# A change to a kernel

A Trainium2 kernel in raw Bass. Each change is traced through the code before it is run; then its result is given, and at the end why.

## The inputs

From the reference program:

~~~python
kernel_name = 'mk_vit_tower_cls_d2_tok_img1024_r4_51289d'
~~~

The reference program's inputs, by name, type and shape:

~~~text
x: float32 [4, 1, 512, 256]
cls_tok: float32 [1, 1, 256]
L0_tok_w_qkv: float32 [768, 256]
L0_tok_b_qkv: float32 [768]
L0_tok_w_out: float32 [256, 256]
L0_tok_b_out: float32 [256]
L0_attn_wq_w: float32 [256, 256]
L0_attn_wq_b: float32 [256]
L0_attn_wk_w: float32 [256, 256]
L0_attn_wk_b: float32 [256]
L0_attn_wv_w: float32 [256, 256]
L0_attn_wv_b: float32 [256]
L0_attn_wo_w: float32 [256, 256]
L0_attn_wo_b: float32 [256]
L0_ffn_moe_router: float32 [256, 8]
L0_ffn_moe_w13: float32 [8, 256, 1024]
L0_ffn_moe_w2: float32 [8, 512, 256]
L1_attn_Wq: float32 [256, 256]
L1_attn_bq: float32 [256]
L1_attn_Wk: float32 [256, 256]
L1_attn_bk: float32 [256]
L1_attn_Wv: float32 [256, 256]
L1_attn_bv: float32 [256]
L1_attn_Wo: float32 [256, 256]
L1_attn_bo: float32 [256]
L1_ffn_gate_wi: float32 [256, 1024]
L1_ffn_gate_bi: float32 [1024]
L1_ffn_gate_wo: float32 [1024, 256]
L1_ffn_gate_bo: float32 [256]
L1_ffn_exp_wi: float32 [8, 256, 1024]
L1_ffn_exp_bi: float32 [8, 1024]
L1_ffn_exp_wo: float32 [8, 1024, 256]
L1_ffn_exp_bo: float32 [8, 256]
~~~

## The kernel

This version passes the check below. Parts that the changes do not touch are left out, as marked.

~~~python
from contextlib import ExitStack, contextmanager
import numpy as np
import concourse.bass as bass
from concourse import mybir
F32 = mybir.dt.float32
BF16 = mybir.dt.bfloat16
U32 = mybir.dt.uint32
I32 = mybir.dt.int32
ALU = mybir.AluOpType
ACT = mybir.ActivationFunctionType
AX_X = mybir.AxisListType.X
P = 128
B = 4
S = 512
D = 256
DC = D // P
NH = 16
HD = D // NH
NQ = S // P
NT = B * NQ
G = 4
HG = NH // G
STRIP = 32
# ... lines 24 to 33 left out
TILES = (2 * (NT * P + B) - E) // P + E
# ... lines 35 to 47 left out
class Chip:
    def __init__(self, nc, stack):
        self.nc, self.stack = nc, stack
# ... lines 51 to 54 left out
    def stage(self):
        with ExitStack() as st:
            yield st
        sems, self.stage_sems = self.stage_sems, []
        self.nc.clear_and_free_semaphores(sems)
        self.nc.all_engine_barrier()
    def fetch(self, eng, pairs):
        for dst, src in pairs:
            eng.dma_start(dst, src).then_inc(self.fetched, 16)
        self.fetches += len(pairs)
    def sbuf(self, stack, name, shape, dt):
        return stack.enter_context(self.nc.sbuf_tensor(name, shape, dt))
    def psum(self, stack, name, shape, dt=F32):
        return stack.enter_context(self.nc.psum_tensor(name, shape, dt))
    def sem(self, stack, name):
        sem = self.nc.alloc_semaphore(name)
# ... lines 71 to 78 stand in the diff
    c.mask_kq = c.sbuf(c.stack, "mask_kq", [P, P], BF16)
    c.pick_cls = c.sbuf(c.stack, "pick_cls", [B, B, P], F32)
    c.before = c.sbuf(c.stack, "before", [P, P], BF16)
    c.ones_bf = c.sbuf(c.stack, "ones_bf", [P, P], BF16)
    c.iota_e = c.sbuf(c.stack, "iota_e", [P, E], F32)
# ... lines 84 to 94 stand in the diff
                pool.memset(c.ident_bf[:, :], 0.0).then_inc(filled, 1)
                pool.memset(c.mask_qk[:, :], 0.0).then_inc(filled, 1)
                pool.memset(c.mask_kq[:, :], 0.0).then_inc(filled, 1)
                pool.memset(c.pick_cls[:, :, :], 0.0).then_inc(filled, 1)
                pool.wait_ge(filled, 5)
                for ident in (c.ident, c.ident_bf):
                    pool.affine_select(out=ident[:, :], in_=ident[:, :], compare_op=ALU.not_equal, fill=1.0,
                                       base=0, pattern=[[-1, P]], channel_multiplier=1).then_inc(filled, 1)
                pool.affine_select(out=c.mask_qk[:, :], in_=c.mask_qk[:, :], compare_op=ALU.is_ge, fill=MASKED,
                                   base=0, pattern=[[-1, P]], channel_multiplier=1).then_inc(filled, 1)
# ... lines 105 to 110 left out
                pool.memset(zeros[:, :, :], 0.0).then_inc(filled, 1)
# ... lines 112 to 126 left out
class Heads:
    def __init__(self, c, stack, tag, width, ahead):
        self.ahead = ahead
        if ahead > 1:
            self.parts = c.sbuf(stack, f"{tag}_parts", [P, SPLIT, 4, S + 1], BF16)
            self.va = c.sbuf(stack, f"{tag}_va", [P, B, G, NQ, HG, STRIP], F32)
# ... lines 133 to 141 left out
        rows = slice(at * HD, (at + n * times) * HD)
        src = parts[part:part + n].rearrange("i d h t -> (i d) h t")
        if times > 1:
            src = parts[part:part + 1].broadcast_to([times, HD, HG, dst.shape[2]])
        sp.dma_start(dst[rows, :, :], src).then_inc(loaded, 16)
        at += n * times
def load_queries(sp, c, b, g, q, loaded):
    load_parts(sp, q, c.qd[b, g], Q_RUNS, loaded)
def load_keys(sp, c, b, g, k, loaded):
    load_parts(sp, k, c.kd[k.shape[2]][b, g], K_RUNS, loaded)
# ... lines 152 to 158 stand in the diff
        full = c.sbuf(st, f"{tag}_full", [P, 2, S + 1], F32)
        rest = c.sbuf(st, f"{tag}_rest", [P, 2, S + 1], F32)
        parts = heads.parts
        lo, mid, hi = parts[:, 0], parts[:, 1], parts[:, 2]
        kcls = c.sbuf(st, f"{tag}_kcls", [P, DC, B], F32)
        va = heads.va
        if rope:
            cos, sin = rope
            turned = c.sbuf(st, f"{tag}_turned", [P, 2, S], F32)
            plain = c.sbuf(st, f"{tag}_plain", [P, 2, S], F32)
# ... lines 169 to 182 left out
        stored = heads.stored
        v_mm = c.sem(st, f"{tag}_v_mm")
        v_ok = c.sem(st, f"{tag}_v_ok")
        v_ones = c.sem(st, f"{tag}_v_ones")
        step_stores = STEP_STORES
        fetched = 16 * c.fetches
        block = st.enter_context(nc.Block())
        def span(k):
            return slice(0 if cls and k // 2 == 1 else 1, S + 1)
        @block.sync
        def _(sp):
            for i in range(4):
                sp.sem_inc(stored[i], 16)
            for b in range(B):
                for k in range(4):
                    which, gg = k // 2, k % 2
                    dst = (c.qd, c.kd[S + 1 if cls else S])[which]
                    sp.wait_ge(hi_ok, b * 4 + (k + 1))
                    sp.wait_ge(mid_ok, b * 4 + (k + 1))
                    sp.wait_ge(lo_ok, 2 + b * 4 + (k + 1))
# ... lines 203 to 214 stand in the diff
        def _(pe):
            pe.wait_ge(c.fetched, fetched)
            if cls:
                for gg in range(DC):
                    for ch in range(DC):
                        pe.matmul(ps_c[:, 0, gg * B:gg * B + B], w[:, ch, D + gg * P:D + gg * P + P],
                                  c.xt[:, ch, :, 0], start=ch == 0, stop=ch == DC - 1)
                for ch in range(DC):
                    mm = pe.matmul(ps_c[0:B, 1, 0:D], c.xt[:, ch, :, 0], w[:, ch, 2 * D:3 * D],
# ... lines 224 to 229 stand in the diff
                    for ch in range(DC):
                        mm = pe.matmul(ps[:, k % 2, :], w[:, ch, which * D + gg * P:which * D + gg * P + P],
                                       c.xt[:, ch, b, 1:S + 1], start=ch == 0, stop=ch == DC - 1)
                    if rope:
                        at = (3 + which) * D + gg * P
                        for ch in range(DC):
                            mm = pe.matmul(ps_rot[:, k % 2, :], w[:, ch, at:at + P],
                                           c.xt[:, ch, b, 1:S + 1], start=ch == 0, stop=ch == DC - 1)
                    mm.then_inc(qk_mm, 1)
                    pe.wait_ge(v_ok, b * NQ + (k + 1))
                    for ch in range(DC):
                        mm = pe.matmul(ps_v[:, k % 2, 0:D], c.xt[:, ch, b, 1 + k * P:1 + k * P + P],
                                       w[:, ch, 2 * D:3 * D], start=ch == 0, stop=ch == DC - 1)
                    mm.then_inc(v_mm, 1)
        @block.vector
        def _(dve):
# ... lines 246 to 250 left out
            if cls:
                dve.wait_ge(cls_mm, 1)
                for gg in range(DC):
                    dve.tensor_scalar(kcls[:, gg, :], ps_c[:, 0, gg * B:gg * B + B], qkb[:, gg, 1:2], None,
                                      ALU.add).then_inc(cls_done, 1)
                dve.tensor_tensor(c.vcls[:, :], ps_c[0:B, 1, 0:D], vb[0:B, :], ALU.add).then_inc(cls_done, 1)
                dve.wait_ge(cls_done, DC + 1)
            if rope:
                dve.tensor_scalar(cos[:, 0, :], cos[:, 0, :], QSCALE, None, ALU.mult).then_inc(tables, 1)
                dve.tensor_scalar(sin[:, 0, :], sin[:, 0, :], QSCALE, None, ALU.mult).then_inc(tables, 1)
                dve.wait_ge(tables, 2)
            per_image = 4 * turns + (2 if cls else 0)
            def split(b, k):
                dve.wait_ge(full_ok, b * 4 + (k + 3))
                dve.wait_ge(hi_ok, b * 4 + (k + 1))
                dve.wait_ge(lo_ok, b * 4 + (k + 1))
# ... lines 267 to 273 stand in the diff
                                  ps_v[:, k % 2, 0:D].rearrange("p (g h d) -> p g h d", g=G, d=HD),
                                  vb[:, :].rearrange("p (g h d) -> p g h d", g=G, d=HD), ALU.add).then_inc(v_ok, 1)
            def image(b, before):
                done = 0
                for k in range(4):
                    which, gg = k // 2, k % 2
                    dve.wait_ge(qk_mm, b * 4 + (k + 1))
                    dve.wait_ge(rest_ok, b * 4 + (k + 1))
                    dve.wait_ge(full_ok, b * 4 + (k + 1))
                    if cls and which == 1:
                        dve.tensor_copy(full[:, k % 2, 0:1], kcls[:, gg, bass.ds(b, 1)]).then_inc(turn_ok, 1)
                        done += 1
                    if rope:
                        dve.scalar_tensor_tensor(out=plain[:, k % 2, :], in0=ps[:, k % 2, :],
                                                 scalar=qkb[:, gg, which:which + 1], in1=cos[:, which, :],
                                                 op0=ALU.add, op1=ALU.mult).then_inc(turn_ok, 1)
                        dve.scalar_tensor_tensor(out=turned[:, k % 2, :], in0=ps_rot[:, k % 2, :],
                                                 scalar=qkb[:, gg, 2 + which:3 + which], in1=sin[:, which, :],
# ... lines 292 to 296 left out
                    else:
                        if cls and which == 1:
                            dve.wait_ge(turn_ok, b * per_image + done)
                        dve.tensor_scalar(full[:, k % 2, 1:], ps[:, k % 2, :], qkb[:, gg, which:which + 1],
# ... lines 301 to 303 left out
                    elif before:
# ... lines 305 to 310 left out
        def _(act):
            def second_part(b, k):
                act.wait_ge(rest_ok, b * 4 + (k + 3))
                act.activation(mid[:, k, span(k)], rest[:, k % 2, span(k)], ACT.Copy).then_inc(mid_ok, 1)
            def image(b, before):
                for k in range(4):
                    act.wait_ge(full_ok, b * 4 + (k + 3))
                    act.wait_ge(stored[k], b * step_stores + 16)
                    act.activation(hi[:, k, span(k)], full[:, k % 2, span(k)], ACT.Copy).then_inc(hi_ok, 1)
                    if k:
                        second_part(b, k - 1)
                    elif before:
                        second_part(b - 1, 3)
            image(0, False)
            with act.Fori(1, B) as b:
                image(b, True)
# ... lines 327 to 336 stand in the diff
                    pool.tensor_tensor(lo[:, k, span(k)], rest[:, k % 2, span(k)], mid[:, k, span(k)],
                                       ALU.subtract).then_inc(lo_ok, 1)
def attend(c, tag, causal, heads, clear=False, fetch=()):
    nc = c.nc
    k0 = 1 if causal else 0
    units = NQ * HG
    plan = FIRST_PASS[causal]
    with c.stage() as st:
        qs, ks, vs, va = heads.qs, heads.ks, heads.vs, heads.va
        et = c.sbuf(st, f"{tag}_et", [P, 2, HG, S], F32)
        pv_rows = c.sbuf(st, f"{tag}_pv_rows", [P, S], F32)
# ... lines 348 to 365 left out
        loaded, v_loaded = heads.loaded, heads.v_loaded
# ... lines 367 to 387 left out
        block = st.enter_context(nc.Block())
# ... lines 389 to 400 left out
        def _(sp):
            for s in range(B * G):
                b, g = s // G, s % G
                if s >= G:
                    sp.wait_ge(pv_mm, 2 + NQ * (s - G + 1))
                if s >= heads.ahead:
                    sp.wait_ge(heads.stored[g // 2], 16 + STEP_STORES * (b + 1))
                    load_queries(sp, c, b, g, qs[g], loaded[g])
                    sp.wait_ge(heads.stored[2 + g // 2], 16 + STEP_STORES * (b + 1))
                    load_keys(sp, c, b, g, ks[g], loaded[g])
                if clear and s == G:
                    for xs in c.xs.values():
                        sp.dma_start(xs.rearrange("(p r) d -> p (r d)", p=P).rearrange("p (n w) -> p n w", w=D),
                                     c.zeros[:, :, :].broadcast_to([P, TILES, D])).then_inc(c.xs_clear, 16)
            c.fetch(sp, fetch)
        @block.gpsimd
        def _(pool):
            for i in range(G):
                pool.memset(ks[i][PARTS * HD:P, :, :], 1.0).then_inc(ready, 1)
            pool.wait_ge(ready, G)
            for s in range(B * G):
                b, g = s // G, s % G
                if s >= G:
                    pool.wait_ge(pv_mm, 2 + NQ * (s - G + 1))
                pool.tensor_copy(vs[g][:, :, :], va[:, b, g, :, :, :].rearrange("p n h s -> p n (h s)")
                                 ).then_inc(v_loaded[g], 1)
        @block.tensor
        def _(pe):
# ... lines 429 to 450 left out
            def turn_neg(b, g):
                pe.wait_ge(neg_ok, b * G + (g + 2))
                if not (isinstance(b, int) and b == 0 and g == 0):
# ... lines 454 to 530 left out
        def _(act):
            def cls_exp(b, g):
                act.wait_ge(sc_ok, b * G + (g + 1))
                if not (isinstance(b, int) and b == 0 and g == 0):
                    act.wait_ge(fin_ok, b * G + g)
                act.activation(p_cls[:, g % 2, :], cls_score[:, :], ACT.Exp).then_inc(pcls_ok, 1)
            def neg_copy(b, g):
                act.wait_ge(nt_mm, b * G + (g + 1))
                for h in range(HG // 2):
                    act.activation(qs[g % G][PARTS * HD:P, h, :], neg_t[h * STRIP:h * STRIP + STRIP, :], ACT.Copy
                                   ).then_inc(nt_out, 1)
            def step(b, g, before, more, more2):
                for kt in range(NQ):
                    act.wait_ge(pv_mm, b * (G * NQ) + (g * NQ + kt + 1))
                    for pr in range(2):
                        act.wait_ge(st_mm, b * (G * 8) + (g * 8 + 2 * kt + pr + 1))
                        act.activation(et[:, kt % 2, 2 * pr:2 * pr + 2, q_from(kt):],
                                       ps_st[:, 2 * pr:2 * pr + 2, q_from(kt):], ACT.Exp).then_inc(exp_ok, 1)
                act.wait_ge(pv_mm, b * (G * NQ) + (g * NQ + NQ + 2))
                act.activation(pv_rows[:, :], ps_pv[:, :], ACT.Copy).then_inc(pv_out, 1)
                if more:
                    neg_copy(b, g + 1)
                if more and causal:
                    cls_exp(b, g + 1)
            act.sem_inc(exp_ok, 2)
            neg_copy(0, 0)
            if causal:
                cls_exp(0, 0)
            over_steps(act, step)
# ... lines 560 to 562 left out
        def _(dve):
            def maxima(b, g, units_now):
                for u in units_now:
                    qt = u // HG
                    if u == 0 and not (isinstance(b, int) and b == 0 and g == 0):
# ... lines 568 to 663 left out
def attend_top(c, tag, heads, w_in, w_out, gate, idx, weight, out):
# ... lines 665 to 677 left out
    w, qkb, vb = w_in
# ... lines 679 to 682 left out
    with c.stage() as st:
        qs, ks, vs = heads.qs, heads.ks, heads.vs
# ... lines 685 to 695 left out
        xt = c.sbuf(st, f"{tag}_next_xt", [P, DC, S], F32)
# ... lines 697 to 700 left out
        va = c.sbuf(st, f"{tag}_next_va", [P, 2, NH, STRIP], F32)
# ... lines 702 to 711 left out
        x_t = c.sbuf(st, "gate_x_t", [P, DC, P], F32)
# ... lines 713 to 729 left out
        loaded, v_loaded = heads.loaded, heads.v_loaded
# ... lines 731 to 789 left out
        v_ones = c.sem(st, f"{tag}_next_v_ones")
# ... lines 791 to 793 left out
        block = st.enter_context(nc.Block())
# ... lines 795 to 803 left out
        before, last = [], {}
# ... lines 805 to 817 left out
        for i in range(4):
            PROJECTED += [(f"quarter{i}", PE, 3.0), (f"first{i}", ACTE, 2.5), (f"rest{i}", POOL, 2.0)]
# ... lines 820 to 930 left out
        def _(sp):
            for b in range(B):
                if b:
                    for k in range(4):
# ... lines 935 to 937 left out
                        if k % 2:
                            sp.wait_ge(v_ok, 2 * (b - 1) + k // 2 + 1)
                            for t in range(2):
                                at = 1 + (k // 2 * 2 + t) * P
                                sp.dma_start(c.vp[b, :, at:at + P, :].rearrange("g p w -> p g w"),
                                             va[:, t, :, :].rearrange("p (g h) s -> p g (h s)", g=G)).then_inc(v_out, 16)
# ... lines 944 to 951 left out
                for g in range(G + 1):
                    if g < G:
                        if b:
                            sp.wait_ge(s_mm, PER_TILE * (NQ * b - 1) + 4 * g + 4)
                        if b or g >= heads.ahead:
# ... lines 957 to 968 left out
        def _(pe):
            def scores(U):
# ... lines 971 to 978 left out
                for h in range(HG):
                    lanes = slice(QS * h, QS * h + QS)
                    mine = slice(QS * j, QS * j + QS)
                    first = 0
                    if own + QS > S:
                        pe.matmul(ps[lanes, base - 1:base], q[0:PARTS * HD, h, mine], k[0:PARTS * HD, h, 0:1],
                                  start=True, stop=True)
                        first = 1
                    pe.matmul(ps[lanes, base:base + own - first], q[0:PARTS * HD, h, mine],
                              k[0:PARTS * HD, h, first:own], start=True, stop=True)
                    mm = pe.matmul(ps[lanes, base + own - first:base + own - first + QS], q[:, h, mine],
# ... lines 990 to 1033 left out
            def quarter(b, k):
# ... lines 1035 to 1038 left out
                for ch in range(DC):
                    mm = pe.matmul(ps_x[:, :], w[:, ch, at:at + P], xt[:, ch, :], start=ch == 0, stop=ch == DC - 1)
                mm.then_inc(qk_mm, 1)
            def value_tiles(b, i):
                if b == 1 and i == 0:
                    pe.wait_ge(v_ones, 3)
                bank_free(pe, f"values{i}", b)
                for t in range(2):
                    tile_at = (2 * i + t) * P
                    for ch in range(DC):
                        pe.matmul(ps_x[:, t * D:t * D + D], xt[:, ch, tile_at:tile_at + P], w[:, ch, 2 * D:3 * D],
                                  start=ch == 0, stop=False)
                    mm = pe.matmul(ps_x[:, t * D:t * D + D], ones[:, :], vb[0:1, :], start=False, stop=True)
# ... lines 1052 to 1077 left out
            def hidden(T, half):
# ... lines 1079 to 1085 left out
                for i in range(HALF):
                    f = HALF * half + i
                    for ch in range(DC):
                        mm = pe.matmul(out[:, i * P:i * P + r], gate_wi[:, ch, f * P:f * P + P],
                                       x_t[:, ch, 0:r], start=ch == 0, stop=ch == DC - 1)
# ... lines 1091 to 1140 left out
        def _(act):
# ... lines 1142 to 1172 left out
            def tiles_out(b, i):
# ... lines 1174 to 1176 left out
                act.activation(xt[:, :, 2 * i * P:2 * (i + 1) * P], ps_x[:, :].rearrange("p (c t) -> p c t", c=DC),
                               ACT.Copy).then_inc(xt_ok, 1)
            def first_part(b, k):
# ... lines 1180 to 1182 left out
                if k // 2:
                    act.activation(full[:, 0:1], c.kcls[:, k % 2, b:b + 1], ACT.Copy).then_inc(kcls_in, 1)
                    act.activation(full[:, 1:], ps_x[:, :], ACT.Identity, bias=qkb[:, k % 2, 1:2]).then_inc(full_ok, 1)
# ... lines 1186 to 1197 left out
            def value_tiles_out(b, i):
                n = 2 * (b - 1) + i
                act.wait_ge(v_mm, n + 1)
                if n == 0:
                    act.wait_ge(v_ones, 3)
                if n:
                    act.wait_ge(v_out, 16 * 2 * n)
                act.activation(va[:, :, :, 0:HD].rearrange("p t h d -> p (t h) d"),
# ... lines 1206 to 1219 left out
            def normed_out(T):
# ... lines 1221 to 1224 left out
                act.activation(x_t[:, :, 0:r], ps_x[:, 0:DC * P].rearrange("p (c t) -> p c t", c=DC)[:, :, 0:r],
# ... lines 1226 to 1253 left out
            def follow(k, half):
# ... lines 1255 to 1257 left out
                for i in range(4):
                    if (b := due(f"first{i}", k, half)) is not None:
# ... lines 1260 to 1376 left out
        def _(dve):
# ... lines 1378 to 1433 left out
            dve.memset(va[:, :, :, HD:HD + 1].rearrange("p t h s -> p (t h) s"), 1.0).then_inc(v_ones, 1)
            dve.memset(va[:, :, :, HD + 1:].rearrange("p t h s -> p (t h) s"), 0.0).then_inc(v_ones, 1)
            dve.memset(ones[:, :], 1.0).then_inc(v_ones, 1)
# ... lines 1437 to 1480 left out
def attend_out(c, tag, wo_dram, bo_dram, residual, cls, keep=None, fetch=()):
    nc = c.nc
    n_all = NT + 1
    tiles = NT + (1 if cls else 0)
    with c.stage() as st:
# ... lines 1486 to 1512 left out
        block = st.enter_context(nc.Block())
# ... lines 1514 to 1516 left out
        def _(sp):
            sp.dma_start(wo[:, :, :], wo_dram).then_inc(w_in, 16)
            sp.dma_start(bo[:, :], bo_dram.partition_broadcast(P)).then_inc(w_in, 16)
            c.fetch(sp, fetch)
# ... lines 1521 to 1557 left out
        def _(act):
            def ctx_copy(n):
                r = rows(n)
                act.wait_ge(t_mm, n + 1)
                if n >= 2:
                    act.wait_ge(o_mm, n - 1)
                act.activation(ctx_t[:, n % 2, :, 0:r],
                               ps_t[:, n % 2, 0:DC * P].rearrange("p (c t) -> p c t", c=DC)[:, :, 0:r],
                               ACT.Copy).then_inc(t_out, 1)
            def deviation(n):
                act.wait_ge(aggr_ok, n + 1)
                act.activation(std[:, n:n + 1], mv[:, n, 1:2], ACT.Sqrt, bias=eps[:, 0:1]).then_inc(std_ok, 1)
            def x_copy(n):
                act.wait_ge(x_mm, n + 1)
                src = ps_x[:, n % 2, 0:DC * P].rearrange("p (c t) -> p c t", c=DC)
                if n < NT:
                    at = 1 + (n % NQ) * P
                    act.activation(c.xt[:, :, n // NQ, at:at + P], src, ACT.Copy).then_inc(x_out, 1)
                else:
                    act.activation(c.xt[:, :, :, 0], src[:, :, 0:B], ACT.Copy).then_inc(x_out, 1)
            act.wait_ge(eps_ok, 1)
            for n in range(n_all + 3):
                if n < tiles:
                    ctx_copy(n)
                if 1 <= n <= n_all:
                    deviation(n - 1)
                if n >= 3:
                    x_copy(n - 3)
# ... lines 1586 to 1623 left out
def dispatch(c, tag, xn, idx):
    nc = c.nc
    n_all = NT + 1
    with c.stage() as st:
# ... lines 1628 to 1630 left out
        begin = c.sbuf(st, f"{tag}_begin", [P, E + 1], F32)
# ... lines 1632 to 1647 left out
        block = st.enter_context(nc.Block())
# ... lines 1649 to 1651 left out
        def _(dve):
# ... lines 1653 to 1674 left out
            then(dve.memset(begin[:, 0:1], 0.0))
            for e in range(E):
                then(dve.tensor_tensor(begin[:, e + 1:e + 2], begin[:, e:e + 1], tiles[:, e:e + 1], ALU.add))
            then(dve.scalar_tensor_tensor(
                out=slot_in[:, :, :], in0=begin[:, 0:E].rearrange("p (a e) -> p a e", a=1).broadcast_to([P, n_all, E]),
# ... lines 1680 to 1688 left out
            then(dve.tensor_tensor(past[:, :, :],
                                   c.iota_t[:, :].rearrange("p (t a) -> p t a", a=1).broadcast_to([P, TILES, E - 1]),
                                   begin[:, 1:E].rearrange("p (a e) -> p a e", a=1).broadcast_to([P, TILES, E - 1]),
# ... lines 1692 to 1694 left out
            dve.tensor_copy(c.used[:, :], begin[:, E:E + 1]).then_inc(row_ok, 1)
        @block.tensor
        def _(pe):
            pe.wait_ge(both_ok, 1)
            pe.matmul(ps_rank[:, 0:n_all * E], c.before[:, :], both[:, :, :], start=True, stop=True
                      ).then_inc(rank_mm, 1)
            pe.matmul(ps_total[:, 0:n_all * E], c.ones_bf[:, :], both[:, :, :], start=True, stop=True
                      ).then_inc(rank_mm, 1)
        @block.gpsimd
        def _(pool):
            pool.wait_ge(c.xs_clear, 16 * len(c.xs))
            pool.wait_ge(row_ok, 3)
            used = pool.value_load(c.used[0:1, 0:1], min_val=0, max_val=TILES)
            with pool.If(used > 0):
                for n in range(n_all):
                    for k in range(2):
                        pool.indirect_dma_start(
                            out=c.xs[tag][:, :], out_offset=bass.IndirectOffsetOnAxis(ap=c.row[:, k, n:n + 1], axis=0),
                            in_=xn[:, n, :], in_offset=None, bounds_check=TILES * P - 1, oob_is_err=False
                        ).then_inc(sent, 16)
                pool.wait_ge(sent, 16 * 2 * n_all)
def run_gated_experts(c, tag, w1, w2, hidden):
    nc = c.nc
    HC = hidden // P
    with c.stage() as st:
# ... lines 1720 to 1740 left out
        block = st.enter_context(nc.Block())
# ... lines 1742 to 1744 left out
        def _(sp):
# ... lines 1746 to 1758 left out
            for i in range(2, TILES + lag):
                if i < SURE_TILES + 2:
                    reload_rows(i)
                elif i < TILES:
# ... lines 1763 to 1767 left out
                elif j >= 0:
                    with sp.If(used > j):
                        store_y(j)
                    with sp.Else():
                        sp.dma_start(c.ys[tag][j * P:(j + 1) * P, :], c.zeros[:, 0, :]).then_inc(y_sent[j % 2], 16)
# ... lines 1773 to 1775 left out
        def _(pe):
# ... lines 1777 to 1784 left out
            def first(it, k, e):
# ... lines 1786 to 1806 left out
            def slot(it, k, e, more, more2):
                turn_hidden(it, k)
                if more:
                    first(it, k + 1, e[k + 1])
# ... lines 1811 to 1817 left out
            first(0, 0, owner(0, 0))
# ... lines 1819 to 1832 left out
        def _(act):
            def rows_copy(it, k):
                act.wait_ge(x_mm, it * 2 + (k + 1))
                if not (isinstance(it, int) and it * 2 + k < 2):
# ... lines 1837 to 1871 left out
        def _(dve):
            def combine(it, k):
                dve.wait_ge(h_mm, it * 2 + (k + 1))
                dve.wait_ge(gate_ok, it * 2 + (k + 1))
                if not (isinstance(it, int) and it * 2 + k < 2):
# ... lines 1877 to 1901 left out
def last_experts(c, tag, xn, idx, weight, w_in_dram, b_in_dram, w_out_dram, b_out_dram, out):
# ... lines 1903 to 1906 left out
    with c.stage() as st:
# ... lines 1908 to 1954 left out
        block = st.enter_context(nc.Block())
# ... lines 1956 to 1967 left out
        owner_f, tiles, begin = high[:, 0, 0:TILES], high[:, 1, 0:E], high[:, 1, E:2 * E + 1]
# ... lines 1969 to 1978 left out
        def _(sp):
# ... lines 1980 to 1982 left out
            with sp.If(hits > 0):
# ... lines 1984 to 1992 left out
                sp.dma_start(b2[:, :, :], b_out_dram.partition_broadcast(P)).then_inc(w_in, 16)
                lag = 3
                for i in range(TILES + lag):
# ... lines 1996 to 2000 left out
                    if j >= 0:
# ... lines 2002 to 2004 left out
                        with sp.Else():
                            sp.dma_start(c.ys[tag][j * P:(j + 1) * P, :], c.zeros[:, 0, :]).then_inc(y_sent[j % 2], 16)
# ... lines 2007 to 2017 left out
        def _(pe):
# ... lines 2019 to 2024 left out
            def first(it, k):
# ... lines 2026 to 2053 left out
            def slot(it, k, more, more2):
                turn_hidden(it, k)
                if more:
                    first(it, k + 1)
# ... lines 2058 to 2061 left out
            with pe.If(hits > 0):
# ... lines 2063 to 2071 left out
                first(0, 0)
# ... lines 2073 to 2080 left out
        def _(act):
            def rows_copy(it, k):
                act.wait_ge(x_mm, it * 2 + (k + 1))
                if not (isinstance(it, int) and it * 2 + k < 2):
# ... lines 2085 to 2153 left out
        def _(dve):
# ... lines 2155 to 2185 left out
            with dve.If(hits > 0):
# ... lines 2187 to 2208 left out
                then(dve.memset(begin[:, 0:1], 0.0))
                for e in range(E):
                    then(dve.tensor_tensor(begin[:, e + 1:e + 2], begin[:, e:e + 1], tiles[:, e:e + 1], ALU.add))
                then(dve.scalar_tensor_tensor(
                    out=slot_in[:, :, :], in0=begin[:, 0:E].rearrange("p (a e) -> p a e", a=1).broadcast_to([P, n_all, E]),
# ... lines 2214 to 2222 left out
                then(dve.tensor_tensor(past[:, :, :],
                                       c.iota_t[:, :].rearrange("p (t a) -> p t a", a=1).broadcast_to([P, TILES, E - 1]),
                                       begin[:, 1:E].rearrange("p (a e) -> p a e", a=1).broadcast_to([P, TILES, E - 1]),
# ... lines 2226 to 2228 left out
                dve.tensor_copy(c.used[:, :], begin[:, E:E + 1]).then_inc(row_ok, 1)
# ... lines 2230 to 2255 left out
def route_moe(c, tag, router_dram, idx, weight):
    nc = c.nc
    n_all = NT + 1
    with c.stage() as st:
# ... lines 2260 to 2275 left out
        block = st.enter_context(nc.Block())
        @block.sync
        def _(sp):
            sp.dma_start(router[:, :, :], router_dram).then_inc(r_in, 16)
        @block.tensor
        def _(pe):
            pe.wait_ge(r_in, 16)
            for n in range(n_all):
                r = P if n < NT else B
                for ch in range(DC):
                    lhs = (c.xt[:, ch, n // NQ, 1 + n % NQ * P:1 + n % NQ * P + P] if n < NT else c.xt[:, ch, :, 0])
                    mm = pe.matmul(ps_l[0:r, n * E:n * E + E], lhs, router[:, ch, :], start=ch == 0, stop=ch == DC - 1)
            mm.then_inc(l_mm, 1)
        @block.vector
        def _(dve):
            dve.memset(logits[:, NT, :], 0.0).then_inc(l_ok, 1)
            dve.wait_ge(l_mm, 1)
            dve.wait_ge(l_ok, 1)
            dve.tensor_copy(logits[:, 0:NT, :], ps_l[:, 0:NT * E].rearrange("p (n e) -> p n e", e=E)).then_inc(l_ok, 1)
            dve.tensor_copy(logits[0:B, NT, :], ps_l[0:B, NT * E:n_all * E]).then_inc(l_ok, 1)
            dve.wait_ge(l_ok, 3)
            for n in range(n_all):
                dve.max(top[:, n, :], logits[:, n, :]).then_inc(top_ok, 1)
            for n in range(n_all):
                dve.wait_ge(top_ok, n + 1)
                dve.max_index(top_at[:, n, :], top[:, n, :], logits[:, n, :]).then_inc(at_ok, 1)
            dve.tensor_tensor(gap[:, :], top[:, :, 1], top[:, :, 0], ALU.subtract).then_inc(gap_ok, 1)
            dve.wait_ge(at_ok, n_all)
            dve.tensor_copy(idx[:, :, :], top_at[:, :, 0:2]).then_inc(chain, 1)
            dve.wait_ge(ratio_ok, 1)
            dve.tensor_scalar(one_more[:, :], ratio[:, :], 1.0, None, ALU.add).then_inc(chain, 1)
            dve.wait_ge(chain, 2)
            dve.reciprocal(weight[:, 0, :], one_more[:, :]).then_inc(chain, 1)
            dve.wait_ge(chain, 3)
            dve.tensor_tensor(weight[:, 1, :], ratio[:, :], weight[:, 0, :], ALU.mult).then_inc(chain, 1)
        @block.scalar
# ... lines 2312 to 2333 stand in the diff
    QUARTERS = 4
    with c.stage() as st:
        got = c.sbuf(st, f"{came}_got", [P, 2, COUNT, D], F32)
        stats = c.sbuf(st, "mixed_stats", [P, COUNT, 6], F32)
        mv = c.sbuf(st, "mixed_mv", [P, COUNT, 2], F32)
        rstd = c.sbuf(st, "mixed_rstd", [P, COUNT], F32)
        eps = c.sbuf(st, "mixed_eps", [P, 1], F32)
        xn = c.ctx
        full = c.sbuf(st, f"{tag}_full", [P, 2, S + 1], F32)
        rest = c.sbuf(st, f"{tag}_rest", [P, 2, S + 1], F32)
        parts = c.sbuf(st, f"{tag}_parts", [P, SPLIT, 4, S + 1], BF16)
        lo, mid, hi = parts[:, 0], parts[:, 1], parts[:, 2]
        xt = c.sbuf(st, f"{tag}_xt", [P, DC, S], F32)
        xc = c.sbuf(st, f"{tag}_xc", [P, DC, B], F32)
        va = c.sbuf(st, f"{tag}_va", [P, G, NQ, HG, STRIP], F32)
# ... lines 2349 to 2377 left out
        v_ones = c.sem(st, f"{tag}_v_ones")
# ... lines 2379 to 2381 left out
        fetched = 16 * (c.fetches + len(fetch))
        block = st.enter_context(nc.Block())
# ... lines 2384 to 2388 left out
        def _(sp):
            c.fetch(sp, fetch)
            for dst, src in ahead:
                sp.dma_start(dst, src).then_inc(c.upper_in, 16)
            for k in range(QUARTERS):
                which, gg = k // 2, k % 2
                dst = (c.qd, c.kd[S + 1])[which]
                sp.wait_ge(hi_ok, k + 1)
                sp.wait_ge(mid_ok, k + 1)
                sp.wait_ge(lo_ok, k + 1)
                for i in range(2):
                    sp.dma_start(dst[0, 2 * gg + i].rearrange("i d h t -> (d h) i t"),
                                 parts[i * HD * HG:(i + 1) * HD * HG, :, k, span(k)]).then_inc(stored, 16)
            sp.wait_ge(v_ok, NQ)
            for g in range(G):
                sp.dma_start(c.vp[0, g, 1:, :].rearrange("(n p) w -> p n w", p=P),
                             va[:, g, :, :, :].rearrange("p n h s -> p n (h s)")).then_inc(v_out, 16)
            sp.wait_ge(vc_ok, 3)
            sp.dma_start(c.vp[:, :, 0, :], vc[:, :, :].rearrange("b (g h) s -> b g (h s)", g=G)).then_inc(v_out, 16)
            sp.wait_ge(stored, 16 * 2 * QUARTERS)
            for g in range(heads.ahead):
                load_step(sp, c, 0, g, heads.qs[g], heads.ks[g], heads.loaded[g])
            sp.wait_ge(v_out, 16 * (G + 1))
        @block.gpsimd
        def _(pool):
            used = pool.value_load(c.used[0:1, 0:1], min_val=0, max_val=TILES)
            pool.memset(got[:, :, NT, :], 0.0).then_inc(clear, 1)
            pool.wait_ge(clear, 1)
            with pool.If(used > 0):
                for i in range(COUNT):
                    n = tile(i)
                    for k in range(2):
                        pool.indirect_dma_start(
                            out=got[:, k, n, :], out_offset=None, in_=c.ys[came][:, :],
                            in_offset=bass.IndirectOffsetOnAxis(ap=c.row[:, k, n:n + 1], axis=0),
                            bounds_check=TILES * P - 1, oob_is_err=False).then_inc(got_in[i], 16)
            with pool.Else():
                for i in range(COUNT):
                    pool.sem_inc(got_in[i], 16 * 2)
        @block.tensor
        def _(pe):
# ... lines 2430 to 2450 left out
            def quarter(k):
# ... lines 2452 to 2456 left out
                for ch in range(DC):
                    mm = pe.matmul(ps[:, k % 2, :], w[:, ch, which * D + gg * P:which * D + gg * P + P],
                                   xt[:, ch, :], start=ch == 0, stop=ch == DC - 1)
# ... lines 2460 to 2462 left out
                for ch in range(DC):
                    mm = pe.matmul(ps_v[:, k % 2, 0:D], xt[:, ch, k * P:k * P + P],
# ... lines 2465 to 2474 left out
        def _(act):
# ... lines 2476 to 2481 left out
            def turned(i):
# ... lines 2483 to 2485 left out
                if i:
                    act.activation(xt[:, :, n * P:n * P + P], src, ACT.Copy).then_inc(t_out, 1)
# ... lines 2488 to 2510 left out
        def _(dve):
# ... lines 2512 to 2533 left out
            def class_tokens():
                dve.wait_ge(c.fetched, fetched)
                dve.wait_ge(cls_mm, 1)
                dve.tensor_scalar(c.qb[:, :], qkb[:, :, 0], QSCALE, None, ALU.mult).then_inc(qb_ok, 1)
                for gg in range(DC):
                    dve.tensor_scalar(c.kcls[:, gg, :], ps_c[:, 0, gg * B:gg * B + B], qkb[:, gg, 1:2], None,
                                      ALU.add).then_inc(cls_done, 1)
                dve.tensor_tensor(c.vcls[:, :], ps_c[0:B, 1, 0:D], vb[0:B, :], ALU.add).then_inc(cls_done, 1)
                dve.wait_ge(cls_done, DC + 1)
                dve.tensor_copy(vc[:, :, 0:HD], c.vcls[:, :].rearrange("b (h d) -> b h d", d=HD)).then_inc(vc_ok, 1)
            def quarter(k):
# ... lines 2545 to 2551 left out
                dve.tensor_scalar(full[:, k % 2, 1:], ps[:, k % 2, :], qkb[:, gg, which:which + 1],
                                  QSCALE if which == 0 else 1.0, ALU.add, ALU.mult).then_inc(full_ok, 1)
            def split(k):
                dve.wait_ge(v_mm, k + 1)
                if k == 0:
                    dve.wait_ge(v_ones, 2)
                dve.tensor_tensor(va[:, :, k, :, 0:HD], ps_v[:, k % 2, 0:D].rearrange(
                    "p (g h d) -> p g h d", g=G, d=HD), vb[:, :].rearrange("p (g h d) -> p g h d", g=G, d=HD),
# ... lines 2560 to 2571 left out
            for q, k in zip(heads.qs, heads.ks):
# ... lines 2573 to 2580 left out
            wide = va[:, :, :, :, :].rearrange("p g n h s -> p (g n h) s")
            dve.memset(wide[:, :, HD:HD + 1], 1.0).then_inc(v_ones, 1)
            dve.memset(wide[:, :, HD + 1:], 0.0).then_inc(v_ones, 1)
# ... lines 2584 to 2609 left out
def projection_buffers(c, stack, a, tag):
    w, qkb = a[f"{tag}_w"], a[f"{tag}_qkb"]
    buffers = (c.sbuf(stack, f"{tag}_w", list(w.shape), F32), c.sbuf(stack, f"{tag}_qkb", list(qkb.shape), F32),
               c.sbuf(stack, f"{tag}_vb", [P, D], F32))
    return buffers, [(buffers[0][:, :, :], w), (buffers[1][:, :, :], qkb),
                     (buffers[2][:, :], a[f"{tag}_vb"].partition_broadcast(P))]
def upper_weights(c, stack, a):
# ... lines 2617 to 2620 left out
    c.upper_in = c.sem(c.stack, "upper_in")
    return (wo, bo), (wi, gbi, gwo, gbo), [
        (gbi[:, :], a["gate_bi"]), (wo[:, :, :], a["top_wo"]), (bo[:, :], a["top_bo"].partition_broadcast(P)),
        (wi[:, :, :], a["gate_wi"]), (gwo[:, :, :], a["gate_wo"]), (gbo[:, :], a["gate_bo"].partition_broadcast(P))]
def program(nc, a, out):
    with ExitStack() as stack:
        c = Chip(nc, stack)
        c.qd = nc.dram_tensor("q_parts", [B, G, SPLIT, HD, HG, S], BF16, kind="Internal").ap()
        c.kd = {w: nc.dram_tensor(f"k{w}_parts", [B, G, SPLIT, HD, HG, w], BF16, kind="Internal").ap()
                for w in (S, S + 1)}
# ... lines 2631 to 2637 stand in the diff
        c.owner = c.sbuf(stack, "owner", [P, TILES], I32)
        c.used = c.sbuf(stack, "used", [P, 1], I32)
        c.hits = c.sbuf(stack, "hits", [P, 1], I32)
        idx = c.sbuf(stack, "idx", [P, NT + 1, 2], F32)
        weight = c.sbuf(stack, "weight", [P, 2, NT + 1], F32)
        c.ctx = c.sbuf(stack, "ctx", [P, NT + 1, D], F32)
        with ExitStack() as wide:
            c.xt = c.sbuf(wide, "xt", [P, DC, B, S + 1], F32)
            w_tok, get_tok = projection_buffers(c, wide, a, "tok")
# ... lines 2647 to 2656 stand in the diff
                heads = Heads(c, near, "rot", S + 1, 2)
                project(c, "rot", *w_rot, cls=True, heads=heads, rope=tables)
                attend(c, "rot", causal=True, heads=heads)
            w13 = c.sbuf(wide, "moe_w13", [P, DC, E, 2 * MOE_HIDDEN], F32)
            w2 = c.sbuf(wide, "moe_w2", [P, MOE_HIDDEN // P, E, D], F32)
            fetch = [(w13[:, ch], a["moe_w13"][:, ch]) for ch in range(DC)] + [(w2[:, :, :, :], a["moe_w2"])]
            attend_out(c, "rot", a["rot_wo"], a["rot_bo"], residual=True, cls=True, keep=c.ctx, fetch=fetch)
            route_moe(c, "moe", a["router"], idx, weight)
            dispatch(c, "moe", c.ctx, idx)
            run_gated_experts(c, "moe", w13, w2, MOE_HIDDEN)
        with ExitStack() as upper:
# ... lines 2668 to 2671 left out
            heads = Heads(c, upper, "top", S + 1, 1)
            gather_project(c, "top", "moe", *w_top, weight, get_top, ahead, heads)
            attend_top(c, "top", heads, w_top, w_out, gate, idx, weight, out)
# ... lines 2675 to 2679 left out
    return _split_rows(np.stack(vectors, axis=1))
# ... lines 2681 to 2684 left out
def layout(inputs):
    i = {k: np.asarray(v) for k, v in inputs.items()}
    a = {}
    a["x_t"] = np.ascontiguousarray(i["x"].reshape(B, S, DC, P).transpose(3, 2, 0, 1))
    a["cls"] = i["cls_tok"].reshape(D)
# ... lines 2690 to 2739 left out
~~~

## The check

Each version is built for the chip and then run in the instruction-level simulator with its race detector on. The run must end, and the outputs must be finite and agree with the reference within bounds. A version can fail by a data race, a semaphore race, a deadlock, NaN or inf, wrong values, a read of memory that it has not written, or a refusal by the build. The simulator fills memory that was never written with NaN and refuses most reads of bytes that still belong to an earlier tile.

## Change 1, to the kernel above

~~~diff
--- before.py
+++ after.py
@@ -71,8 +71,7 @@
         if stack is not self.stack:
             self.stage_sems.append(sem)
         return sem
-def constants(c):
-    nc = c.nc
+def constant_buffers(c):
     c.ident = c.sbuf(c.stack, "ident", [P, P], F32)
     c.ident_bf = c.sbuf(c.stack, "ident_bf", [P, P], BF16)
     c.mask_qk = c.sbuf(c.stack, "mask_qk", [P, P], BF16)
@@ -84,11 +83,32 @@
     c.iota_t = c.sbuf(c.stack, "iota_t", [P, TILES], F32)
     c.steps = c.sbuf(c.stack, "steps", [P, NT + 1], F32)
     c.valid = c.sbuf(c.stack, "valid", [P, NT + 1], F32)
-    c.zeros = zeros = c.sbuf(c.stack, "zeros", [P, 1, D], F32)
+    c.zeros = c.sbuf(c.stack, "zeros", [P, 1, D], F32)
     c.xs_clear = c.sem(c.stack, "xs_clear")
+    c.x_in = [c.sem(c.stack, f"x_in{b}") for b in range(B)]
+    c.cls_in = c.sem(c.stack, "cls_in")
+def begin(c, x_t, cls, fetch, heads):
+    nc = c.nc
+    zeros = c.zeros
     with c.stage() as st:
         filled = c.sem(st, "const_filled")
+        cleared = c.sem(st, "cleared")
         with nc.Block() as block:
+            @block.sync
+            def _(sp):
+                c.fetch(sp, fetch[0:1])
+                for b in range(B):
+                    sp.dma_start(c.xt[:, :, b, 1:], x_t[:, :, b]).then_inc(c.x_in[b], 16)
+                    if b == 0:
+                        c.fetch(sp, fetch[1:])
+                sp.wait_ge(cleared, 1)
+                sp.dma_start(c.h[0:B, NT, :], cls.partition_broadcast(B)).then_inc(c.cls_in, 16)
+            @block.vector
+            def _(dve):
+                dve.memset(c.h[:, NT, :], 0.0).then_inc(cleared, 1)
+                wide = heads.va[:, :, :, :, :, :].rearrange("p b g n h s -> p (b g n h) s")
+                dve.memset(wide[:, :, HD:HD + 1], 1.0)
+                dve.memset(wide[:, :, HD + 1:], 0.0)
             @block.gpsimd
             def _(pool):
                 pool.memset(c.ident[:, :], 0.0).then_inc(filled, 1)
@@ -152,7 +172,7 @@
 def load_step(sp, c, b, g, q, k, loaded):
     load_queries(sp, c, b, g, q, loaded)
     load_keys(sp, c, b, g, k, loaded)
-def project(c, tag, w, qkb, vb, cls, heads, rope=None):
+def project(c, tag, w, qkb, vb, cls, heads, rope=None, first=False):
     nc = c.nc
     turns = 2 if rope else 0
     with c.stage() as st:
@@ -203,12 +223,12 @@
                     for i in range(2):
                         sp.dma_start(dst[b, 2 * gg + i].rearrange("i d h t -> (d h) i t"),
                                      parts[i * HD * HG:(i + 1) * HD * HG, :, k, span(k)]).then_inc(stored[k], 16)
-                    if (b, k) in ((2, 0), (2, 3)):
-                        g = k // 3
+                    if (b, k) in ((1, 1), (1, 3)):
+                        g = k // 2
                         sp.wait_ge(stored[0], 16 + step_stores)
                         load_queries(sp, c, 0, g, heads.qs[g], heads.loaded[g])
-                    elif (b, k) in ((2, 1), (3, 0)):
-                        g = b - 2
+                    elif (b, k) in ((1, 2), (2, 0)):
+                        g = b - 1
                         sp.wait_ge(stored[2], 16 + step_stores)
                         load_keys(sp, c, 0, g, heads.ks[g], heads.loaded[g])
         @block.tensor
@@ -224,6 +244,8 @@
                                    start=ch == 0, stop=ch == DC - 1)
                 mm.then_inc(cls_mm, 1)
             for b in range(B):
+                if first:
+                    pe.wait_ge(c.x_in[b], 16)
                 for k in range(4):
                     which, gg = k // 2, k % 2
                     pe.wait_ge(full_ok, b * 4 + (k + 1))
@@ -267,7 +289,7 @@
                 dve.tensor_tensor(rest[:, k % 2, span(k)], full[:, k % 2, span(k)], hi[:, k, span(k)],
                                   ALU.subtract).then_inc(rest_ok, 1)
                 n = b * NQ + k
-                if isinstance(b, int) and n == 0:
+                if isinstance(b, int) and n == 0 and not first:
                     dve.wait_ge(v_ones, 2)
                 dve.wait_ge(v_mm, n + 1)
                 dve.tensor_tensor(va[:, bass.ds(b, 1), :, k, :, 0:HD].rearrange("p a g h d -> p (a g) h d"),
@@ -327,10 +349,10 @@
             second_part(B - 1, 3)
         @block.gpsimd
         def _(pool):
-            wide = va[:, :, :, :, :, :].rearrange("p b g n h s -> p (b g n h) s")
-            pool.memset(wide, 0.0).then_inc(v_ones, 1)
-            pool.wait_ge(v_ones, 1)
-            pool.memset(wide[:, :, HD:HD + 1], 1.0).then_inc(v_ones, 1)
+            if not first:
+                wide = va[:, :, :, :, :, :].rearrange("p b g n h s -> p (b g n h) s")
+                pool.memset(wide[:, :, HD + 1:], 0.0).then_inc(v_ones, 1)
+                pool.memset(wide[:, :, HD:HD + 1], 1.0).then_inc(v_ones, 1)
             with pool.Fori(0, B) as b:
                 for k in range(4):
                     pool.wait_ge(mid_ok, b * 4 + (k + 1))
@@ -2312,22 +2334,6 @@
         def _(act):
             act.wait_ge(gap_ok, 1)
             act.activation(ratio[:, :], gap[:, :], ACT.Exp).then_inc(ratio_ok, 1)
-def load_patches(c, x_t, cls, fetch):
-    with c.stage() as st:
-        x_in = c.sem(st, "x_in")
-        cleared = c.sem(st, "cleared")
-        with c.nc.Block() as block:
-            @block.sync
-            def _(sp):
-                for ch in range(DC):
-                    sp.dma_start(c.xt[:, ch, :, 1:], x_t[:, ch]).then_inc(x_in, 16)
-                c.fetch(sp, fetch)
-                sp.wait_ge(cleared, 1)
-                sp.dma_start(c.h[0:B, NT, :], cls.partition_broadcast(B)).then_inc(x_in, 16)
-                sp.wait_ge(x_in, 16 * (DC + 1))
-            @block.gpsimd
-            def _(pool):
-                pool.memset(c.h[:, NT, :], 0.0).then_inc(cleared, 1)
 def gather_project(c, tag, came, w, qkb, vb, weight, fetch, ahead, heads):
     nc = c.nc
     COUNT = NT + 1
@@ -2631,7 +2637,7 @@
         c.vp = nc.dram_tensor("v_by_position", [B, G, S + 1, P], F32, kind="Internal").ap()
         c.xs = {t: nc.dram_tensor(f"{t}_xs", [TILES * P, D], F32, kind="Internal").ap() for t in ("moe", "last")}
         c.ys = {t: nc.dram_tensor(f"{t}_ys", [TILES * P, D], F32, kind="Internal").ap() for t in ("moe", "last")}
-        constants(c)
+        constant_buffers(c)
         c.h = c.sbuf(stack, "h", [P, NT + 1, D], F32)
         c.vcls = c.sbuf(stack, "vcls", [B, D], F32)
         c.row = c.sbuf(stack, "row", [P, 2, NT + 1], U32)
@@ -2647,10 +2653,10 @@
             w_rot, get_rot = projection_buffers(c, wide, a, "rot")
             tables = [c.sbuf(wide, f"rot_{name}", [P, 2, S], F32) for name in ("cos", "sin")]
             get_rot += [(t[:, h, :], a[name]) for t, name in zip(tables, ("cos", "sin")) for h in range(2)]
-            load_patches(c, a["x_t"], a["cls"], get_tok)
             with ExitStack() as near:
                 heads = Heads(c, near, "tok", S, 2)
-                project(c, "tok", *w_tok, cls=False, heads=heads)
+                begin(c, a["x_t"], a["cls"], get_tok, heads)
+                project(c, "tok", *w_tok, cls=False, heads=heads, first=True)
                 attend(c, "tok", causal=False, heads=heads, clear=True, fetch=get_rot)
             attend_out(c, "tok", a["tok_wo"], a["tok_bo"], residual=False, cls=False)
             with ExitStack() as near:
~~~

### Trace

1. The hunks, in order.
   - `constants` becomes `constant_buffers`. It only allocates, and adds `c.x_in[0..3]` and `c.cls_in` on `c.stack`.
   - A new `begin` holds the old constant fills. It adds a sync program (fetches, four `c.xt` loads, the class row into `c.h[0:B, NT, :]`) and a vector program (memset of `c.h[:, NT, :]`, two memsets of `heads.va`).
   - `project` gains `first`.
   - The early loads move from images 2 and 3 to images 1 and 2.
   - PE waits `c.x_in[b]` when `first`.
   - DVE skips `v_ones` when `first`.
   - Pool's `va` memsets become two disjoint ones, skipped when `first`.
   - `load_patches` is removed.
   - `program` calls `constant_buffers`, then `Heads`, `begin` and `project(..., first=True)`.

2. Allocation. `c.h` is allocated after `constant_buffers(c)` but before `begin`. `c.xt` and `heads.va` also exist by then, because `Heads(c, near, "tok", S, 2)` precedes `begin` and `ahead` is 2, so `self.va` is made. `begin` allocates no SBUF, so no space sum changes. Five more semaphores are taken while stages free theirs, which is small growth.

3. Could the exit of `begin` clear the semaphores of `Heads`? `stage()` clears `self.stage_sems`, and `sem` appends when the stack is not `self.stack`. The allocation lines of `Heads` are left out. In the passing kernel `heads.loaded` is incremented in `project` and waited on in `attend`, with the stage exit of `project` between. A stage-listed semaphore would already be lost there, so the printed flow requires them to be outside the list.

4. Patch loads. `x_t` has layout [P, DC, B, S], so `x_t[:, :, b]` is [128, 2, 512], matching `c.xt[:, :, b, 1:]`. Each image increments its own `c.x_in[b]` by 16. PE runs `pe.wait_ge(c.x_in[b], 16)` at the top of b = 0, 1, 2, 3, before the matmuls that read `c.xt[:, ch, b, 1:S + 1]`. The DMAs may still be in flight when the stage ends; `c.x_in` is not stage-owned and is not cleared. With `cls=False` nothing in `project` reads column 0. The removed wait on `x_in` is thus replaced for patches.

5. Fetches. `c.fetch(sp, fetch[0:1])`, then at b == 0 `c.fetch(sp, fetch[1:])`, count 3 pairs, as `get_tok` has. `fetched = 16 * c.fetches` in `project` is evaluated afterwards, giving 48, and PE waits for it.

6. `heads.va`. The view `p (b g n h) s` is [128, 256, 32]. DVE writes column 16 with 1.0 and columns 17 to 31 with 0.0, disjoint bytes, so no wait is needed between them. Columns 0:16 are written later by the `v_ok` adds for every b and k. Neither memset carries an increment, but the later reader is Pool in `attend`, on the far side of `self.nc.all_engine_barrier()` in `stage`, and these are engine instructions, not DMAs. The deciding ordering is that barrier together with the Block exits. The adds in `project` write other columns. Column coverage is complete.

7. The non-first path. `wide[:, :, HD + 1:]` and `wide[:, :, HD:HD + 1]` are disjoint and both increment `v_ones`. DVE still waits for 2, the full total, and cannot pass early.

8. Moved loads. Does `sp.wait_ge(stored[0], 16 + step_stores)` still prove image 0 is stored when image 1's k = 0 stores are already in flight at (1, 1)? ScalarE writes image 1's `hi` only after `act.wait_ge(stored[k], b * step_stores + 16)`, with b = 1 the same value. SP issues image 1's stores only after `hi_ok >= 5`. So the level is reached by image 0 alone. At (1, 1) g = 0 and at (1, 3) g = 1; both groups come from k = 0, i = 0 and 1. Keys at (1, 2) give g = 0 and at (2, 0) give g = 1, with `stored[2]` guarded likewise by `hi_ok >= 7`. Each slot is loaded once, so the counts on `loaded` are unchanged. DRAM reads touch the groups of image 0 whose stores these waits cover, and image 1's stores touch other bytes.

9. Constants. Pool still fills under `filled` with wait 5, and the new `cleared` is separate. DVE's memset of `c.h[:, NT, :]` increments `cleared` and SP waits for 1 before the class DMA, so the write-after-write is ordered. Lines 112 to 126 are left out and unchanged.

10. The class row. The removed block ended with `sp.wait_ge(x_in, 16 * (DC + 1))`, which covered both patch loads and the class DMA. In the new code the class DMA does `.then_inc(c.cls_in, 16)`. Who waits for `c.cls_in`? No added line does. The name does not exist in the passing kernel, so no unchanged line that executes can name it. The increment therefore has no waiter.

11. Is the row read? `attend_out(c, "tok", ..., residual=False, cls=False)` has `n_all = NT + 1` and `tiles = NT`. `deviation` runs for n = 0..16 and `x_copy(16)` fills `c.xt[:, :, :, 0]`, while `ctx_copy` stops at 15. Tile 16 has no projected context, so its statistics and normalised rows must come from the pre-filled `c.h[:, NT, :]`. The exact vector lines are left out, but the class DMA has no other purpose. The `rot` residual is a second consumer.

12. Does anything else order the DMA before that read? The barrier waits for engines, and no printed line waits on this DMA's completion. Later SP DMAs (stores, loads, `wo`) are waited on through other semaphores. The Trainium skill's page "DMA: Bandwidth & Descriptors" says completion is not FIFO per issuing engine and that only the full semaphore increment shows the data landed. Those waits may therefore be no substitute. The row will in practice land long before, so values would likely be right, but the accesses may be unordered.

13. Weighing. Patches, `va`, fetch counts and the moved loads all close on printed waits. What remains is the write of `c.h[0:B, NT, :]` with no wait on `c.cls_in` before `attend_out` reads it. That wait is missing on every schedule. A race detector should be expected to report an unordered DMA write against a read. The residual chance of passing lies in the detector ordering DMAs of one queue or draining them at a barrier. The forecast is a data race.

Verdict before the run: it fails with a data race (chance of passing: 22 in 100).

### Result

The version failed with a semaphore race.

~~~text
SemaphoreRace: The program ends on core 0 but no engine of the core is ordered after these semaphore increments. Wait for each on core 0 before the program ends (a plain Pool drain also waits for Pool's own DMAs):
  semaphore $106 cls_in: SP (I-60) (incremented it to 16)
~~~

## Trying a fix

Step 10 found this fault: semaphore $106 `cls_in`, which SP instruction I-60 brings to 16, has no waiter. A wait for 16 must come before the program ends; SP's last lines in the `first` call of `project` suffice, and the stage's barrier follows.

~~~diff
--- before.py
+++ after.py
@@ -232,4 +232,6 @@
                         sp.wait_ge(stored[2], 16 + step_stores)
                         load_keys(sp, c, 0, g, heads.ks[g], heads.loaded[g])
+            if first:
+                sp.wait_ge(c.cls_in, 16)
         @block.tensor
         def _(pe):
~~~

SP observes the full 16 of the class DMA, and the barrier at the stage's exit passes that order to every engine before `attend_out` reads `c.h`. The increment is certain, so no deadlock arises, and no count or space changes. The remaining risk is a fault hidden behind this message, such as wrong values; a pass is likely. Chance of passing: 87 in 100.

The patched version passed the check.

The run confirms that a wait for the full 16 at the end of SP's program in `project` clears the message and that no further fault is reported; the patched version was not run on a chip. The patch cures the fault and keeps every part of the change; `project` now cannot end before the class row has landed. SP's program in `attend` is another place. That `attend_out` reads the row rests on left-out lines.

## Why change 1 failed

The deciding rule comes from the message: some engine of the core must be ordered after each DMA's increment before the program ends. Before the change, `load_patches` gave the class DMA to `x_in` and closed with `sp.wait_ge(x_in, 16 * (DC + 1))`, which covered the two patch loads and the class row together. The change replaced the patch part with `pe.wait_ge(c.x_in[b], 16)` and dropped the class part.

On a chip, the DMA page says completion is not FIFO per issuing engine and only the full increment shows landed data. The readers' lines are left out and much work lies between; actual harm is unclear and not run.

The trace in hindsight. Step 10 reached the cause: "The increment therefore has no waiter." The error is in steps 12 and 13, which turned that into an unordered "DMA write against a read" and forecast a data race. Two things were assumed: that the detector would report the row's read, whose lines step 11 inferred rather than saw, and that the dangling increment was no fault in itself. Step 13 placed the residual chance of passing in the detector's treatment of DMAs, although a DMA's increment after which no engine is ordered fails on its own. The diff showed it: `.then_inc(c.cls_in, 16)` with no wait on `c.cls_in` in any line. The message names no data race; why none was reported is not shown. The patched version also puts a wait for the class DMA's full count before the reads named in step 12.

Step 3 closes the `loaded` semaphores partly by what the passing kernel must do. The unchanged allocation lines are left out, so it is an inference.

To carry over. When a combined wait is split over new semaphores, see that some engine is ordered after every new DMA increment before the program ends. For a DMA issued from SP, as here, a wait for the full count does that; the message says that a plain Pool drain also waits for Pool's own DMAs. A DMA's increment after which no engine is ordered by the program's end is a semaphore race to this checker even if no data race is reported.
